# A change to a kernel

A Trainium2 kernel in Tile. Each change is traced through the code before it is run; then its result is given, and at the end why.

## The inputs

The reference program's inputs, by name, type and shape:

~~~text
L0_attn_x: float32 [16, 1024, 256]
L0_attn_ln_gamma: float32 [256]
L0_attn_ln_beta: float32 [256]
L0_attn_Wq: float32 [256, 256]
L0_attn_bq: float32 [256]
L0_attn_Wk: float32 [256, 256]
L0_attn_bk: float32 [256]
L0_attn_Wv: float32 [256, 256]
L0_attn_bv: float32 [256]
L0_attn_Wo: float32 [256, 256]
L0_attn_bo: float32 [256]
L0_ffn_combine_weights: float32 [2048, 8]
L0_ffn_top_idx: int32 [512, 8]
L0_ffn_W1: float32 [8, 256, 1024]
L0_ffn_b1: float32 [8, 1024]
L0_ffn_W2: float32 [8, 1024, 256]
L0_ffn_b2: float32 [8, 256]
L0_c: float32 [16, 256]
L0_wmod: float32 [256, 1536]
~~~

## The kernel

This version passes the check below. Parts that the changes do not touch are left out, as marked.

~~~python
from contextlib import ExitStack
import numpy as np
import concourse.bass as bass
import concourse.tile as tile
from concourse import mybir
from concourse.bass import ts
from concourse.masks import make_identity
from concourse._compat import with_exitstack
F32 = mybir.dt.float32
BF16 = mybir.dt.bfloat16
F32R = mybir.dt.float32r
I32 = mybir.dt.int32
# ... lines 13 to 15 left out
P = 128
# ... lines 17 to 46 left out
):
    nc = tc.nc
    B, L, D = x.shape
    H = 16
    DH = D // H
    KC = D // P
    NT = L // P
    GH = 4
    NG = H // GH
    W = 32
    QC = 512
    QW = 256
    NC = L // QC
    TC = QC // P
    scale = 1.0 / float(np.sqrt(DH))
    const = ctx.enter_context(tc.tile_pool(name="const", bufs=1))
    dram = ctx.enter_context(tc.tile_pool(name="dram", bufs=1, space=bass.MemoryType.DRAM))
    ident = const.tile([P, P], F32, name="ident")
    make_identity(nc, ident)
    eps = const.tile([P, NT], F32, name="eps")
    nc.vector.memset(eps, EPS)
    mhalf = const.tile([P, NT], F32, name="mhalf")
    nc.vector.memset(mhalf, -0.5)
    C, E = top_idx.shape
    NCT = C // P
    N = combine.shape[0]
    shift = L.bit_length() - 1
    assert L == 1 << shift
# ... lines 75 to 83 left out
            out_offset=None,
            in_=table,
            in_offset=bass.IndirectOffsetOnAxis(ap=index, axis=0),
        )
    mod_a = dram.tile([B, 3 * D], F32, name="mod_a")
    mod_b = dram.tile([B, 2 * D], F32, name="mod_b")
    mod_g = dram.tile([B, D], F32, name="mod_g")
    mod_c = dram.tile([B, 3 * D], F32, name="mod_c")
# ... lines 92 to 105 stand in the diff
    NF = FF // P
    def big_tile(shape, name):
        return big.tile(shape, F32, name=name, tag="x")
    def weights_1(e):
        X[e]["w1"] = big_tile([P, KC, FF], f"w1_{e}")
        nc.sync.dma_start(out=X[e]["w1"], in_=W1[e].rearrange("(k p) f -> p k f", p=P))
    def weights_2(e):
        X[e]["w2"] = big_tile([P, NF, D], f"w2_{e}")
        nc.sync.dma_start(out=X[e]["w2"], in_=W2[e].rearrange("(k p) d -> p k d", p=P))
    def first_mod():
        X[0]["mod"] = big_tile([P, NCT, 2 * D], "modg_0")
    def rows_mod(e, t):
        gather(X[e]["mod"][:, t, :], mod_b[:, :], bidx[:, t, e : e + 1])
    with ExitStack() as actx:
        wts = actx.enter_context(tc.tile_pool(name="wts", bufs=1))
        ps_s = actx.enter_context(tc.tile_pool(name="ps_s", bufs=6, space=bass.MemoryType.PSUM))
        ps_1 = actx.enter_context(tc.tile_pool(name="ps_1", bufs=1, space=bass.MemoryType.PSUM))
        two = actx.enter_context(tc.tile_pool(name="two", bufs=2))
        wk = actx.enter_context(tc.tile_pool(name="wk", bufs=2))
        S = [dict() for _ in range(B)]
        def load_x(b):
            S[b]["x"] = big_tile([P, NT, D], f"x_{b}")
            for half in range(NC):
                nc.sync.dma_start(
                    out=S[b]["x"][:, ts(half, TC), :],
                    in_=x[b, ts(half, QC), :].rearrange("(t p) d -> p t d", p=P),
                )
        def load_mod(b):
            S[b]["mod"] = two.tile([P, 3, D], F32, name=f"mod_{b}", tag="mod", bufs=4)
            nc.sync.dma_start(
                out=S[b]["mod"].rearrange("p a d -> p (a d)"),
# ... lines 137 to 141 left out
        def spare(tag, name):
            return wk.tile([P, QC], F32, name=name, tag=tag)
        c_sb = wts.tile([P, KC, B], F32, name="c_sb")
        sg = wts.tile([P, KC, B], F32, name="sg")
        wm = [wk.tile([P, GH, QC], F32, name=f"wm{k}", tag="p", bufs=3) for k in range(KC)]
        wm = [t.rearrange("p g q -> p (g q)") for t in wm]
        mod = wk.tile([P, GH, QC], F32, name="mod", tag="p", bufs=3).rearrange("p g q -> p (g q)")
# ... lines 149 to 151 left out
        wo_sb = wts.tile([P, KC, D], F32, name="wo_sb")
# ... lines 153 to 156 left out
        cosT = wts.tile([P, L], F32, name="cosT")
        sinT = wts.tile([P, L], F32, name="sinT")
# ... lines 159 to 163 left out
        def modulation(half):
# ... lines 165 to 167 left out
            for n in range(2):
                ps = ps_s.tile([P, QC], F32, name=f"pmod{half}_{n}", tag="s")
# ... lines 170 to 178 left out
            sc, g = m3[:, D : 2 * D], m3[:, 2 * D : 3 * D]
# ... lines 180 to 193 left out
        def tables():
            for dst, tab, o in ((cosT, tabs[0], 0), (sinT, tabs[1], 1)):
                for c in range(NC):
                    wide = spare("rot10", f"wide_{o}_{c}").rearrange("p (t q) -> p t q", q=P)
# ... lines 198 to 216 left out
        def indices():
            nc.sync.dma_start(out=idx, in_=top_idx.rearrange("(t p) e -> p t e", p=P))
            nc.vector.tensor_single_scalar(bidx, idx, shift, ALU.arith_shift_right)
            nc.vector.tensor_scalar_min(widx, idx, float(N - 1))
            nc.vector.tensor_copy(idxf, idx)
            ptok = ps_1.tile([NCT * E, P], F32, name="ptok", tag="misc")
            nc.tensor.transpose(ptok, idxf.rearrange("p t e -> p (t e)"), ident)
            tok = wts.tile([NCT * E, P], F32, name="tok")
            nc.scalar.copy(tok, ptok)
            nc.sync.dma_start(out=tok_d[:, :], in_=tok)
        v_tiles = [
            wts.tile([P, NT, H * VW + W - VW], F32, name=f"v_pad{n}", tag=f"v_pad{n}") for n in range(2)
# ... lines 229 to 233 left out
        ops_d = [dram.tile([2, H, DH, L], F32, name=f"ops{n}", tag=f"ops{n}") for n in range(2)]
        def constants():
            nc.gpsimd.memset(dmask, 0.0)
            nc.gpsimd.affine_select(
# ... lines 238 to 242 left out
                pattern=[[-1, P]],
                channel_multiplier=1,
            )
            one = spare("rot11", "one")[:GH, :]
            nc.vector.memset(one, 1.0)
            for n in range(RING):
                nc.vector.memset(q_ring[n], 0.0)
                nc.gpsimd.memset(k_ring[n], 0.0)
                nc.sync.dma_start(
                    out=k_ring[n][DH::W, :].rearrange("h (c t) -> h c t", c=NC),
                    in_=one[:, None, :].to_broadcast([GH, NC, QC]),
                )
            for t in v_tiles:
                nc.gpsimd.memset(t, 0.0)
                nc.vector.memset(
# ... lines 258 to 264 stand in the diff
            def stat(of, i):
                if i == 0:
# ... lines 267 to 280 stand in the diff
                if u == 0:
                    mine["n"] = wk.tile([P, TC], F32, name=f"nmr_{of}_{b}_{half}", tag="nmr")
                    nc.vector.scalar_tensor_tensor(mine["n"], mine["mean"], -1.0, mine["r"], ALU.mult, ALU.mult)
                h = s["h", half]
                for i in (2 * u, 2 * u + 1):
                    nc.scalar.activation(
                        h[:, i, :],
                        s["x"][:, half * TC + i, :] if of == "x" else h[:, i, :],
                        AF.Identity,
                        bias=mine["n"][:, i : i + 1],
                        scale=mine["r"][:, i : i + 1],
                    )
            def row(n):
                return (bo_bc[:, None, :] if n is None else s["mod"][:, n : n + 1, :]).to_broadcast([P, 2, D])
            def turn(u, n, op):
                h = s["h", half][:, ts(u, 2), :]
                passes.tensor_tensor(h, h, row(n), op)
            def rest(u, n, op):
                if n is None and u == 0 and b > 0:
                    mine["rest"] = wk.tile([P, TC, D], F32, name=f"r_{b}_{half}", tag="r", bufs=1)
                elif n is None and u == 0:
                    if half == 0:
                        s["rest"] = big_tile([P, NT, D], "r_0")
                    mine["rest"] = s["rest"][:, ts(half, TC), :]
                r = mine["rest"][:, ts(u, 2), :]
                (passes if n is None else nc.gpsimd).tensor_tensor(r, s["h", half][:, ts(u, 2), :] if n is None else r, row(n), op)
# ... lines 307 to 312 stand in the diff
                + [("v", lambda u=u: norm("x", u)) for u in range(2)]
                + [("g", lambda u=u: turn(u, 1, ALU.mult)) for u in range(2)]
                + [("g", lambda u=u: turn(u, 0, ALU.add)) for u in range(2)]
                + [("v", lambda i=i: stat("h", i)) for i in range(TC)]
                + [("g", lambda: whole("h"))]
                + [("g", lambda u=u: rest(u, None, ALU.add)) for u in range(2)]
                + [("v", lambda u=u: norm("h", u)) for u in range(2)]
                + [("g", lambda u=u: rest(u, 2, ALU.mult)) for u in range(2)]
                + [("g", lambda u=u: onto(u)) for u in range(2)]
            )
        def step_xT(b, half, k):
            s = S[b]
            if k == 0:
                s["xnT", half] = wk.tile([P, KC, QC], F32, name=f"xnT_{b}_{half}", tag="xnT")
# ... lines 327 to 329 left out
            else:
                pt = ps_1.tile([P, TC, P], F32, name=f"ptx_{b}_{half}_{k}", tag="misc")
            for i in range(TC):
                nc.tensor.transpose(pt[:, i, :], s["h", half][:, i, ts(k, P)], ident)
            nc.scalar.activation(
                s["xnT", half][:, k, :],
                pt.rearrange("p t q -> p (t q)"),
                AF.Identity,
# ... lines 338 to 343 stand in the diff
            if b == 0:
                ps = ps_s.tile([P, QC], F32, name=f"pqk_{b}_{half}_{n}_{e}_{u}", tag="s")[:, :QW]
            else:
                ps = ps_1.tile([P, QW], F32, name=f"pqk_{b}_{half}_{n}_{e}_{u}", tag="misc")
            for k in range(KC):
# ... lines 349 to 355 stand in the diff
                    s["rot", e, f][:, ts(u, QW)],
                    ps,
                    bcol[:, n, e : e + 1],
                    tab[:, half * QC + u * QW : half * QC + (u + 1) * QW],
# ... lines 360 to 365 stand in the diff
            nc.gpsimd.tensor_tensor(first, first, s["rot", 1, 1], ALU.subtract)
            nc.gpsimd.tensor_tensor(second, second, s["rot", 1, 0], ALU.add)
            for o, t in ((0, first), (HD, second)):
                nc.sync.dma_start(out=ops_d[b % 2][n, :, o : o + HD, ts(half, QC)], in_=t)
        def step_v(b, t):
            pv = ps_1.tile([P, D], F32, name=f"pv_{b}_{t}", tag="misc")
            for k in range(KC):
                nc.tensor.matmul(
                    pv,
                    lhsT=S[b]["xnT", t // TC][:, k, ts(t % TC, P)],
                    rhs=wv_sb[:, k, :],
                    start=(k == 0),
                    stop=(k == KC - 1),
                )
            nc.scalar.copy(
                v_tiles[b % 2][:, t, 0 : H * VW].rearrange("p (h c) -> p h c", c=VW)[:, :, 0:DH],
                pv.rearrange("p (h d) -> p h d", d=DH),
            )
        def prepare(b):
            return (
                [[lambda half=half, k=k: step_xT(b, half, k) for k in range(KC)] for half in range(NC)],
                [
                    [
# ... lines 389 to 391 left out
                        for u in range(QC // QW)
                    ]
                    for half in range(NC)
                ],
                [[lambda half=half, n=n: step_rot(b, half, n) for n in range(2)] for half in range(NC)],
                [lambda t=t: step_v(b, t) for t in range(NT)],
            )
        def slot(b, G):
            return (b * NG + G) % RING
        def operands(b, G, half=None):
            cols = slice(0, L) if half is None else ts(half, QC)
            for n, ring in enumerate((q_ring, k_ring)):
                dst = ring[slot(b, G)]
                for h in range(GH):
                    nc.sync.dma_start(
                        out=dst[W * h : W * h + DH, cols], in_=ops_d[b % 2][n, G * GH + h, :, cols]
                    )
                if n == 0 and (b, G) != (0, 0):
                    zero = dmask[:GH, None, 0:QW].to_broadcast([GH, L // QW, QW])
                    nc.sync.dma_start(out=dst[DH::W, :].rearrange("h (c t) -> h c t", t=QW), in_=zero)
# ... lines 412 to 434 stand in the diff
                        return
                    masked = wk.tile([P, QC], F32, name=f"masked_{b}_{G}_{i}_{h}", tag="masked", bufs=1)
                    nc.vector.tensor_tensor_reduce(
                        out=masked[:, 0:w],
                        in0=sc[:, 0:w],
                        in1=dmask[:, QC - w : QC],
                        scale=-1.0,
                        scalar=mt[half][:, 0, h, i % TC : i % TC + 1] if c else -NEG,
                        op0=ALU.add,
                        op1=ALU.min,
                        accum_out=dst,
                    )
                return product, rest
            def place(half):
                n = GH * TC
                pt = ps_1.tile([n, P], F32, name=f"pm_{b}_{G}_{half}", tag="misc")
                nc.tensor.transpose(pt, mt[half][:, half].rearrange("p h t -> p (h t)"), ident)
                mr = wk.tile([n, P], F32, name=f"mr_{b}_{G}_{half}", tag="mr")
                nc.scalar.copy(mr, pt)
# ... lines 454 to 511 stand in the diff
                oT = wk.tile([P, QC], F32, name=f"oT_{b}_{G}_{c}", tag="oT")
                nc.scalar.copy(oT, acc[c])
                def turn():
                    pt = ps_1.tile([P, TC, P], F32, name=f"po_{b}_{G}_{c}", tag="misc")
                    for k in range(TC):
# ... lines 517 to 534 stand in the diff
                if b + 1 == B:
                    pt = ps_s.tile([P, QC], F32, name=f"pn_{b}_{c}_{k}", tag="s").rearrange("p (t q) -> p t q", q=P)
                else:
                    pt = ps_1.tile([P, TC, P], F32, name=f"pn_{b}_{c}_{k}", tag="misc")
                for i in range(TC):
                    nc.tensor.transpose(pt[:, i, :], s["o", c][:, i, ts(k, P)], ident)
                nc.scalar.copy(oTs[c][:, k, :], pt.rearrange("p t q -> p (t q)"))
            def out_(c, t):
                t0 = c * TC + t
                if b + 1 == B:
                    po = ps_s.tile([P, QC], F32, name=f"pw_{b}_{t0}", tag="s")[:, :D]
                else:
                    po = ps_1.tile([P, D], F32, name=f"pw_{b}_{t0}", tag="misc")
                for k in range(KC):
# ... lines 549 to 564 stand in the diff
                        )
                if t % 2 == 0 or (b, c) == (B - 1, NC - 1):
                    return
                nc.gpsimd.tensor_tensor(y, y, s["x"][:, t0 - 1 : t0 + 1, :], ALU.add)
                for dst in (rows, out):
                    nc.sync.dma_start(
                        out=dst[b * L + (t0 - 1) * P : b * L + (t0 + 1) * P, :].rearrange("(t p) d -> p t d", p=P),
                        in_=y,
                    )
# ... lines 574 to 582 stand in the diff
                want = -(-len(items) * (at - first + 1) // (last - first - 3))
                count = {"v": 0, "g": 0}
                while n < min(want, len(items)):
                    kind, item = items[n]
                    if kind == "v" and (count["g"] or count["v"] == 2) or kind == "g" and room[at] <= 0:
                        break
                    room[at] -= kind == "g"
                    count[kind] += 1
# ... lines 591 to 603 stand in the diff
        with tc.manual_schedule(engines=ORDERED | {ET.SP}):
            nc.sync.dma_start(out=c_sb, in_=cT.rearrange("(k p) b -> p k b", p=P))
            load_wm(0)
            load_x(0)
            raw = [spare("rot00", f"raw{n}").rearrange("p (k n) -> p k n", k=KC) for n in range(2)]
            tabs = [
                spare("rot01", f"tab{n}")[:, : NT * DH].rearrange("p (t d) -> p t d", d=DH) for n in range(2)
            ]
            for n, src in enumerate((Wq, Wk)):
                nc.scalar.dma_start(out=raw[n], in_=src.rearrange("(k p) n -> p k n", p=P))
            for n, src in enumerate((rope_cos, rope_sin)):
                nc.scalar.dma_start(out=tabs[n], in_=src)
            nc.scalar.activation(sg, c_sb, AF.Sigmoid)
            nc.scalar.dma_start(out=wo_sb, in_=Wo.rearrange("(k p) n -> p k n", p=P))
            nc.scalar.dma_start(out=bvc, in_=bv.rearrange("(k p) -> p k", p=P))
            nc.scalar.dma_start(out=bo_bc, in_=bo.partition_broadcast(P))
            for n, src in enumerate((bq, bk)):
# ... lines 621 to 625 left out
            hs = [steps_h(0, half) for half in range(NC)]
            turns, turned, rots, vs = prep[0]
            do(hs[0][:5])
            modulation(0)
            load_mod(0)
            do(hs[1][:5])
# ... lines 632 to 635 left out
            do(hs[0][5:7] + hs[1][5:7])
            tables()
            output_bias()
            do(hs[0][7:11] + hs[0][16:18] + hs[1][7:11] + hs[0][11:16] + hs[0][18:20])
            do(turns[0])
# ... lines 641 to 644 left out
            do(hs[1][16:18] + hs[1][11:16] + hs[1][18:20])
            for half in range(NC):
                if half:
                    do(turns[1])
                for n in range(2):
                    do(turned[half][4 * n : 4 * n + 4] + rots[half][n : n + 1])
                operands(0, 0, half)
            units, place = maxima(0, 0)
            def own(n):
                product, rest = units[n]
# ... lines 655 to 673 stand in the diff
            do(prep[1][0][0][:1])
        actx.enter_context(tc.manual_schedule(engines=ORDERED))
        for b in range(B):
            at0 = b * NG * NS
            at = lambda n, items: extra[at0 + n].extend(items)
            w = [at0 + n for n in wide]
            t = [at0 + n for n in narrow]
            each(prep[b][3][NT - 2 :], w[0:2])
# ... lines 682 to 727 stand in the diff
                    lambda e=e, t=t: gather(cw[:, e, t, :], combine[:, :], widx[:, t, e : e + 1])
                )
        behind = None
        for b in range(B):
            for G in range(NG):
# ... lines 733 to 771 stand in the diff
    fc = ctx.enter_context(tc.tile_pool(name="fc", bufs=1))
    fw = ctx.enter_context(tc.tile_pool(name="fw", bufs=2))
    fk = ctx.enter_context(tc.tile_pool(name="fk", bufs=2))
    fps = ctx.enter_context(tc.tile_pool(name="fps", bufs=2, space=bass.MemoryType.PSUM))
    ctx.enter_context(tc.manual_schedule(engines=ORDERED))
    fx = ctx.enter_context(tc.tile_pool(name="fx", bufs=4))
    b1_sb = fc.tile([P, E, NF], F32, name="b1_sb")
    tokb = fc.tile([P, NCT, E, P], F32, name="tokb")
    times = fc.tile([P, E, NCT], F32, name="times")
    mv = fc.tile([P, E, NCT, 2], F32, name="fmv")
    rstd = fc.tile([P, E, NCT], F32, name="frstd")
# ... lines 783 to 785 left out
    def rows_gate(e):
        X[e]["gate"] = fw.tile([P, NCT, D], F32, name=f"gate_{e}", tag="gate")
        for t in range(NCT):
            gather(X[e]["gate"][:, t, :], mod_g[:, :], bidx[:, t, e : e + 1])
    def rows_x(e):
        X[e]["x"] = fx.tile([P, NCT, D], F32, name=f"xg_{e}", tag="xg")
        for t in range(NCT):
            gather(X[e]["x"][:, t, :], rows[:, :], idx[:, t, e : e + 1])
    ALL = range(NCT)
    def stats(e, at=ALL):
        st = fk.tile([P, NCT, 6], F32, name=f"fst_{e}_{at[0]}", tag="fst")
        for t in at:
            nc.vector.bn_stats(st[:, t, :], X[e]["x"][:, t, :])
        for t in at:
            nc.vector.bn_aggr(mv[:, e, t, :], st[:, t, :])
    def powers(e, at=ALL):
        r = rstd[:, e, at[0] : at[-1] + 1]
        nc.gpsimd.tensor_tensor(r, mv[:, e, at[0] : at[-1] + 1, 1], eps[:, : len(at)], ALU.add)
        nc.gpsimd.tensor_tensor(r, r, mhalf[:, : len(at)], ALU.pow)
    def hidden(e, at=ALL):
        s = X[e]
        if at[0] == 0:
            s["hn"] = fk.tile([P, NCT, D], F32, name=f"hn_{e}", tag="hn")
        for t in at:
            nc.vector.tensor_scalar(
                s["hn"][:, t, :], s["x"][:, t, :], mv[:, e, t, 0:1], rstd[:, e, t : t + 1], ALU.subtract, ALU.mult
# ... lines 812 to 814 left out
        nc.vector.tensor_tensor(hn, hn, s["mod"][:, part, D : 2 * D], ALU.mult)
        nc.vector.tensor_tensor(hn, hn, s["mod"][:, part, 0:D], ALU.add)
    def turned(e, at=ALL):
# ... lines 818 to 821 left out
        for k in range(KC):
# ... lines 823 to 825 left out
            copy = nc.vector.tensor_copy if e else nc.scalar.copy
            copy(s["hT"][:, k, at[0] * P : (at[-1] + 1) * P], s["pt"][k][:, part, :].rearrange("p t q -> p (t q)"))
    def first(e):
# ... lines 829 to 847 left out
    def second(e):
        s = X[e]
        y = fk.tile([P, NCT, D], F32, name=f"fy_{e}", tag="fy")
        for t in range(NCT):
            po = fps.tile([P, D], F32, name=f"fo_{e}_{t}", tag="fo")
            for f in range(NF):
                nc.tensor.matmul(
                    po, lhsT=s["gT"][:, f, ts(t, P)], rhs=s["w2"][:, f, :], start=(f == 0), stop=(f == NF - 1)
# ... lines 856 to 881 left out
    for at in halves:
        stats(0, at)
        powers(0, at)
    for at in halves:
# ... lines 886 to 928 left out
def laid_out(inputs):
    a = {k: np.asarray(v) for k, v in inputs.items()}
    _, L, D = a["L0_attn_x"].shape
    E, FF = a["L0_ffn_b1"].shape
# ... lines 933 to 955 left out
def build(arrays):
    import concourse.bacc as bacc
    nc = bacc.Bacc("TRN2", target_bir_lowering=False, num_devices=1)
    args = [
        nc.dram_tensor(n, v.shape, mybir.dt.from_np(v.dtype), kind="ExternalInput").ap()
        for n, v in arrays.items()
    ]
    B, L, D = arrays["in_x_dram"].shape
    args.append(nc.dram_tensor("out_0_dram", (B * L, D), F32, kind="ExternalOutput").ap())
# ... lines 965 to 972 left out
~~~

## The check

Each version is built for the chip and then run in the instruction-level simulator with its race detector on. The run must end, and the outputs must be finite and agree with the reference within bounds. A version can fail by a data race, a semaphore race, a deadlock, NaN or inf, wrong values, a read of memory that it has not written, or a refusal by the build. The simulator fills memory that was never written with NaN and refuses most reads of bytes that still belong to an earlier tile. Tile gives a tile its slot at its first write; tiles of one tag take their slots in the order in which the code first writes them, while other ready work may be reordered; a deadlock over slots is found when the kernel is built.

## Change 1, to the kernel above

~~~diff
--- before.py
+++ after.py
@@ -92,14 +92,18 @@
     rows = dram.tile([B * L, D], F32, name="rows")
     VW = DH + 1
     HD = DH // 2
-    blocks = [(c, j) for c in range(NC) for j in range((c + 1) * TC)]
+    blocks = [[(c, j)] for c in range(NC) for j in range((c + 1) * TC)]
+    MAX_BLOCKS = (
+        [[(i, 0)] for i in range(TC - 1, -1, -1)]
+        + [[(i, 0)] for i in range(TC, NT)]
+        + [[(i, 1)] for i in range(NT - 1, TC - 1, -1)]
+    )
+    for units in (blocks, MAX_BLOCKS):
+        for last in (NC * TC + TC - 1, TC - 1):
+            units[last - 1] += units.pop(last)
     NS = len(blocks)
-    mid = TC
-    MAX_BLOCKS = (
-        [(i, 0) for i in range(TC - 1, -1, -1)]
-        + [(i, 0) for i in range(TC, NT)]
-        + [(i, 1) for i in range(NT - 1, TC - 1, -1)]
-    )
+    mid = TC - 1
+    PAIRS = mid - 1, NS - 1
     big = ctx.enter_context(tc.tile_pool(name="big", bufs=4))
     X = [dict() for _ in range(E)]
     FF = W1.shape[2]
@@ -258,7 +262,7 @@
                     t[:, :, 0 : H * VW].rearrange("p t (h c) -> p t h c", c=VW)[:, :, :, DH : DH + 1], 1.0
                 )
         max_d = [dram.tile([NC, GH, QC], F32, name=f"max{n}", tag=f"max{n}") for n in range(2)]
-        def steps_h(b, half):
+        def steps_h(b, half, named=False):
             s = S[b]
             mine = {}
             passes = nc.vector if (b, half) == (0, 0) else nc.gpsimd
@@ -267,14 +271,18 @@
                     mine["st"] = wk.tile([P, TC, 6], F32, name=f"st_{of}_{b}_{half}", tag="st")
                 src = s["x"][:, half * TC + i, :] if of == "x" else s["h", half][:, i, :]
                 nc.vector.bn_stats(mine["st"][:, i, :], src)
+            def moments(of):
+                mine["mv"] = wk.tile([P, TC, 2], F32, name=f"mv_{of}_{b}_{half}", tag="mv")
+                for i in range(TC):
+                    nc.vector.bn_aggr(mine["mv"][:, i, :], mine["st"][:, i, :])
+                mine["mean"] = mine["mv"][:, :, 0]
+            def power(of):
+                mine["r"] = wk.tile([P, TC], F32, name=f"rstd_{of}_{b}_{half}", tag="rstd")
+                nc.gpsimd.tensor_tensor(mine["r"], mine["mv"][:, :, 1], eps[:, :TC], ALU.add)
+                nc.gpsimd.tensor_tensor(mine["r"], mine["r"], mhalf[:, :TC], ALU.pow)
             def whole(of):
-                mv = wk.tile([P, TC, 2], F32, name=f"mv_{of}_{b}_{half}", tag="mv")
-                for i in range(TC):
-                    nc.vector.bn_aggr(mv[:, i, :], mine["st"][:, i, :])
-                mine["r"] = wk.tile([P, TC], F32, name=f"rstd_{of}_{b}_{half}", tag="rstd")
-                mine["mean"] = mv[:, :, 0]
-                nc.gpsimd.tensor_tensor(mine["r"], mv[:, :, 1], eps[:, :TC], ALU.add)
-                nc.gpsimd.tensor_tensor(mine["r"], mine["r"], mhalf[:, :TC], ALU.pow)
+                moments(of)
+                power(of)
             def norm(of, u):
                 if of == "x" and u == 0:
                     s["h", half] = wk.tile([P, TC, D], F32, name=f"h_{b}_{half}", tag="h")
@@ -307,6 +315,20 @@
             def onto(u):
                 xh = s["x"][:, half * TC + 2 * u : half * TC + 2 * u + 2, :]
                 nc.gpsimd.tensor_tensor(xh, xh, mine["rest"][:, ts(u, 2), :], ALU.add)
+            if named:
+                pieces = {f"{of}{i}": lambda of=of, i=i: stat(of, i) for of in "xh" for i in range(TC)}
+                for of in "xh":
+                    pieces[of + " moments"] = lambda of=of: moments(of)
+                    pieces[of + " power"] = lambda of=of: power(of)
+                for u in range(2):
+                    pieces[f"x norm{u}"] = lambda u=u: norm("x", u)
+                    pieces[f"scale{u}"] = lambda u=u: turn(u, 1, ALU.mult)
+                    pieces[f"shift{u}"] = lambda u=u: turn(u, 0, ALU.add)
+                    pieces[f"bias{u}"] = lambda u=u: rest(u, None, ALU.add)
+                    pieces[f"h norm{u}"] = lambda u=u: norm("h", u)
+                    pieces[f"gate{u}"] = lambda u=u: rest(u, 2, ALU.mult)
+                    pieces[f"onto{u}"] = lambda u=u: onto(u)
+                return pieces
             return (
                 [("v", lambda i=i: stat("x", i)) for i in range(TC)]
                 + [("g", lambda: whole("x"))]
@@ -338,6 +360,11 @@
                 bias=bet[:, k : k + 1],
                 scale=gam[:, k : k + 1],
             )
+        between = []
+        defer = [False]
+        def drain():
+            while between:
+                between.pop(0)()
         def step_qk(b, half, n, e, u):
             s = S[b]
             xt = s["xnT", half]
@@ -349,7 +376,7 @@
                 nc.tensor.matmul(
                     ps, lhsT=wqk[:, k, n, e, :], rhs=xt[:, k, ts(u, QW)], start=(k == 0), stop=(k == KC - 1)
                 )
-            for f, tab in enumerate((cosT, sinT)):
+            def times(f, tab):
                 if u == 0:
                     s["rot", e, f] = wk.tile([P, QC], F32, name=f"rot_{b}_{half}_{n}_{e}_{f}", tag=f"rot{e}{f}")
                 nc.vector.scalar_tensor_tensor(
@@ -360,6 +387,9 @@
                     ALU.add,
                     ALU.mult,
                 )
+            between.extend([lambda: times(0, cosT), lambda: times(1, sinT)])
+            if not defer[0]:
+                drain()
         def step_rot(b, half, n):
             s = S[b]
             first, second = s["rot", 0, 0], s["rot", 0, 1]
@@ -412,23 +442,30 @@
         def maxima(b, G):
             mt = {}
             q, k = q_ring[slot(b, G)], k_ring[slot(b, G)]
-            def block(i, c):
-                half = i // TC
+            def unit(parts):
+                half = parts[0][0] // TC
                 if half not in mt:
                     mt[half] = wk.tile([P, half + 1, GH, TC], F32, name=f"mt_{b}_{G}_{half}", tag=f"mt{half}")
-                w = min(QC, (i + 1) * P - c * QC)
+                w = [min(QC, (i + 1) * P - c * QC) for i, c in parts]
                 def product(h):
+                    i, c = parts[0]
                     sc = ps_s.tile([P, QC], F32, name=f"m_{b}_{G}_{i}_{c}_{h}", tag="s")
                     rows = slice(W * h, W * (h + 1))
-                    nc.tensor.matmul(
-                        sc[:, 0:w],
-                        lhsT=q[rows, ts(i, P)],
-                        rhs=k[rows, c * QC : c * QC + w],
-                        start=True,
-                        stop=True,
-                    )
+                    for n, (i, c) in enumerate(parts):
+                        nc.tensor.matmul(
+                            sc[:, sum(w[:n]) : sum(w[: n + 1])],
+                            lhsT=q[rows, ts(i, P)],
+                            rhs=k[rows, c * QC : c * QC + w[n]],
+                            start=True,
+                            stop=True,
+                        )
                     return sc
                 def rest(h, sc):
+                    for n, (i, c) in enumerate(parts):
+                        least(h, i, c, w[n], sc[:, sum(w[:n]) : sum(w[: n + 1])])
+                        if between and (n or len(parts) == 1):
+                            between.pop(0)()
+                def least(h, i, c, w, sc):
                     dst = mt[half][:, c, h, i % TC : i % TC + 1]
                     if c < half:
                         nc.vector.tensor_reduce(dst, sc[:, 0:w], AX.X, ALU.max, negate=True)
@@ -454,58 +491,67 @@
                 d = max_d[G % 2]
                 nc.sync.dma_start(out=d[half].rearrange("h (t p) -> (h t) p", p=P), in_=mr)
                 nc.sync.dma_start(out=q[DH::W, ts(half, QC)], in_=d[half])
-            units = [block(*u) for u in MAX_BLOCKS]
+            units = [unit(u) for u in MAX_BLOCKS]
             return units, place
         def attend(b, G):
             s = S[b]
             acc, ps = {}, {}
             q, k = q_ring[slot(b, G)], k_ring[slot(b, G)]
-            def scores(c, j):
-                q0 = max(c * QC, j * P)
-                w = (c + 1) * QC - q0
+            def spans(parts):
+                o = 0
+                for c, j in parts:
+                    q0 = max(c * QC, j * P)
+                    w = (c + 1) * QC - q0
+                    yield c, j, q0 - c * QC, o, o + w
+                    o += w
+            def scores(parts):
+                places = list(spans(parts))
+                c, j = parts[0]
+                end = places[-1][-1]
                 def product(h):
                     sc = ps_s.tile([P, QC], F32, name=f"s_{b}_{G}_{c}_{j}_{h}", tag="s")
                     rows = slice(W * h, W * (h + 1))
-                    nc.tensor.matmul(
-                        sc[:, 0:w],
-                        lhsT=k[rows, ts(j, P)],
-                        rhs=q[rows, q0 : q0 + w],
-                        start=True,
-                        stop=True,
-                    )
+                    for c_, j_, q0, o, e in places:
+                        nc.tensor.matmul(
+                            sc[:, o:e],
+                            lhsT=k[rows, ts(j_, P)],
+                            rhs=q[rows, c_ * QC + q0 : (c_ + 1) * QC],
+                            start=True,
+                            stop=True,
+                        )
                     return sc
                 def rest(h, sc):
                     if h == 0:
                         ps[c, j] = wk.tile([P, GH, QC], F32, name=f"p_{b}_{G}_{c}_{j}", tag="p", bufs=3)
                     p = ps[c, j]
-                    nc.scalar.activation(p[:, h, 0:w], sc[:, 0:w], AF.Exp, scale=scale)
-                    if h == GH - 1 and j * P >= c * QC:
+                    nc.scalar.activation(p[:, h, 0:end], sc[:, 0:end], AF.Exp, scale=scale)
+                    if h % 2 == 1 and j * P >= c * QC:
+                        mine = p[:, h - 1 : h + 1, :].rearrange("p h (n w) -> p h n w", n=2)[:, :, : len(parts), 0:P]
                         nc.gpsimd.affine_select(
-                            out=p[:, :, 0:P],
-                            in_=p[:, :, 0:P],
+                            out=mine,
+                            in_=mine,
                             compare_op=ALU.is_ge,
                             fill=0.0,
                             base=0,
-                            pattern=[[0, GH], [1, P]],
+                            pattern=[[0, 2], [0, len(parts)], [1, P]],
                             channel_multiplier=-1,
                         )
                 return product, rest
-            def values(c, j):
+            def values(parts):
                 v = v_tiles[b % 2]
-                q0 = max(c * QC, j * P)
-                w = (c + 1) * QC - q0
-                last = (c + 1) * TC - 1
-                if j == 0:
-                    acc[c] = ps_1.tile([P, QC], F32, name=f"o_{b}_{G}_{c}", tag="acc")
-                for g in range(GH):
-                    h = G * GH + g
-                    nc.tensor.matmul(
-                        acc[c][W * g : W * (g + 1), QC - w : QC],
-                        lhsT=v[:, j, h * VW : h * VW + W],
-                        rhs=ps[c, j][:, g, 0:w],
-                        start=(j == 0),
-                        stop=(j == last),
-                    )
+                p = ps[parts[0]]
+                for c, j, q0, o, e in spans(parts):
+                    if j == 0:
+                        acc[c] = ps_1.tile([P, QC], F32, name=f"o_{b}_{G}_{c}", tag="acc")
+                    for g in range(GH):
+                        h = G * GH + g
+                        nc.tensor.matmul(
+                            acc[c][W * g : W * (g + 1), q0:QC],
+                            lhsT=v[:, j, h * VW : h * VW + W],
+                            rhs=p[:, g, o:e],
+                            start=(j == 0),
+                            stop=(j == (c + 1) * TC - 1),
+                        )
             def finish(c):
                 if G == 0:
                     s["o", c] = wk.tile([P, TC, D], F32, name=f"o_{b}_{c}", tag=f"o{c}")
@@ -517,18 +563,22 @@
                         nc.tensor.transpose(pt[:, k, :], oT[:, ts(k, P)], ident)
                     p4 = pt.rearrange("p t (g c) -> p t g c", c=W)
                     rden = wk.tile([P, TC, GH], F32, name=f"rden_{b}_{G}_{c}", tag="rden")
-                    nc.vector.reciprocal(rden, p4[:, :, :, DH])
-                    nc.vector.tensor_tensor(
-                        s["o", c][:, :, G * GH * DH : (G + 1) * GH * DH].rearrange("p t (g d) -> p t g d", d=DH),
-                        p4[:, :, :, 0:DH],
-                        rden[:, :, :, None].to_broadcast([P, TC, GH, DH]),
-                        ALU.mult,
-                    )
+                    def divided():
+                        nc.vector.tensor_tensor(
+                            s["o", c][:, :, G * GH * DH : (G + 1) * GH * DH].rearrange("p t (g d) -> p t g d", d=DH),
+                            p4[:, :, :, 0:DH],
+                            rden[:, :, :, None].to_broadcast([P, TC, GH, DH]),
+                            ALU.mult,
+                        )
+                    between.extend([lambda: nc.vector.reciprocal(rden, p4[:, :, :, DH]), divided])
                 return turn
             return scores, values, finish
         def project(b):
             s = S[b]
             oTs = {}
+            def gated():
+                s["wo"] = wk.tile([P, KC, D], F32, name=f"wo_{b}", tag="wo", bufs=1)
+                nc.gpsimd.tensor_tensor(s["wo"], wo_sb, s["mod"][:, 2:3, :].to_broadcast([P, KC, D]), ALU.mult)
             def turn(c, k):
                 if k == 0:
                     oTs[c] = wk.tile([P, KC, QC], F32, name=f"onT_{b}_{c}", tag="onT")
@@ -549,16 +599,18 @@
                     nc.tensor.matmul(
                         po,
                         lhsT=oTs[c][:, k, ts(t, P)],
-                        rhs=wo_sb[:, k, :],
+                        rhs=s["wo"][:, k, :],
                         start=(k == 0),
                         stop=(k == KC - 1),
                     )
                 if t % 2 == 0:
                     s["y"] = wk.tile([P, 2, D], F32, name=f"y_{b}_{t0}", tag="y")
                 y = s["y"]
-                nc.vector.tensor_tensor(y[:, t % 2, :], po, s["mod"][:, 2, :], ALU.mult)
                 if (b, c) == (B - 1, NC - 1):
-                    nc.vector.tensor_tensor(y[:, t % 2, :], y[:, t % 2, :], s["x"][:, t0, :], ALU.add)
+                    nc.vector.tensor_tensor(y[:, t % 2, :], po, s["x"][:, t0, :], ALU.add)
+                else:
+                    nc.scalar.copy(y[:, t % 2, :], po)
+                if (b, c) == (B - 1, NC - 1):
                     for dst in (rows, out):
                         nc.sync.dma_start(
                             out=dst[b * L + t0 * P : b * L + (t0 + 1) * P, :], in_=y[:, t % 2, :]
@@ -574,9 +626,9 @@
             return [
                 ([lambda c=c, k=k: turn(c, k) for k in range(KC)], [lambda c=c, t=t: out_(c, t) for t in range(TC)])
                 for c in range(NC)
-            ]
+            ], gated
         extra = [[] for _ in range((B + 1) * NG * NS)]
-        room = [1, 1, 0, 3, 3, 3, 3, 2, 2, 1, 0, 1] * (B * NG)
+        inside = [[] for _ in range((B + 1) * NG * NS)]
         def spread(items, first, last):
             n = 0
             for at in range(first, last):
@@ -591,13 +643,35 @@
                     extra[at].append(item)
                     n += 1
             assert n == len(items), (n, len(items), first, last)
-        wide = [G * NS + n for G in range(NG) for n in range(NS) if n % TC < 2 or TC <= n < NS - 2]
+        room = [1, 1, 1, 3, 3, 3, 2, 2, 1, 1] * (B * NG)
+        wide = [G * NS + n for G in range(NG) for n in range(NS) if n not in PAIRS]
+        def steps(places):
+            return [G * NS + n for G, group in enumerate(places) for n in group]
+        QK = steps([(3, 4, 5, 6, 7), (0, 3, 4, 5, 6, 7), (0, 1, 3, 4, 5), ()])
+        ROT = steps([(7,), (5,), (2, 6), ()])
+        VALUES = steps([(8,), (1, 8), (), (1, 7, 8)])
+        OUT = steps([(), (), (6, 7, 8), (0,)]), steps([(), (), (), (3, 4, 5, 6)])
+        H_AT = (
+            "x0 0 7, x1 0 8, x2 0 9, x3 0 9, x moments 1 0, x power 1 0, x norm0 1 1, scale0 1 3, x norm1 1 4, "
+            "shift0 1 4, scale1 1 5, shift1 1 6, h0 1 7, h1 1 8, h2 1 9, h3 1 9, h moments 2 0, h power 2 0, "
+            "bias0 2 3, bias1 2 4, h norm0 2 4, gate0 2 4, h norm1 2 5, gate1 2 5, onto0 2 5, onto1 2 5",
+            "x0 1 0, x1 1 1, x2 1 2, x3 1 2, x moments 1 7, x power 1 7, x norm0 1 8, scale0 1 9, x norm1 2 1, "
+            "shift0 2 1, scale1 2 3, shift1 2 3, h0 2 7, h1 2 8, h2 2 9, h3 2 9, h moments 3 0, h power 3 0, "
+            "bias0 3 2, bias1 3 2, gate0 3 3, gate1 3 3, h norm0 3 4, h norm1 3 5, onto0 3 5, onto1 3 5",
+        )
+        def place_h(b, half, at0):
+            pieces = steps_h(b, half, named=True)
+            for entry in H_AT[half].split(", "):
+                name, G, n = entry.rsplit(" ", 2)
+                dve = name[:2] in ("x0", "x1", "x2", "x3", "h0", "h1", "h2", "h3") or name.endswith("moments")
+                (inside if dve else extra)[at0 + int(G) * NS + int(n)].append(pieces.pop(name))
+            assert not pieces, pieces.keys()
         narrow = [G * NS + n for G in range(NG) for n in (TC - 1, NS - 1)]
         def each(items, places):
             for item, n in zip(items, places, strict=True):
                 extra[n].append(item)
         prep = [prepare(b) for b in range(B)]
-        proj = [project(b) for b in range(B)]
+        proj, gated = zip(*(project(b) for b in range(B)))
         def do(items):
             for item in items:
                 (item[1] if isinstance(item, tuple) else item)()
@@ -655,19 +729,19 @@
                 tiles = [product(h) for h in range(GH)]
                 for h in range(GH):
                     rest(h, tiles[h])
-            for n in range(TC):
+            for n in range(mid):
                 own(n)
             do(hs[0][20:] + hs[1][20:])
             operands(0, 1)
             modulation(1)
             next_h = [steps_h(1, half) for half in range(NC)]
-            for n in range(TC, NS):
+            for n in range(mid, NS):
                 own(n)
-                if n == TC:
+                if n == mid:
                     place(0)
-                m = n - TC
+                m = n - mid
                 do(vs[: NT - 2][m : m + 1])
-                do(next_h[0][3 * m : 3 * m + 3])
+                do(next_h[0][4 * m : 4 * m + 4])
             place(1)
             indices()
             load(2)
@@ -682,46 +756,47 @@
             if b + 1 < B:
                 turns, turned, rots, vs = prep[b + 1]
                 each(turns[0][1:], t[0:1])
-                each(turns[1], t[1:3] if b else [at0 + NS + 2, at0 + NS + 3])
-                each(turned[0], w[2:10])
-                each(turned[1], w[10:18])
-                for rot, n in zip(rots[0] + rots[1], (w[5], at0 + NS + 3, w[13], at0 + 2 * NS + 3), strict=True):
-                    extra[n].append(rot)
-                    room[n] -= 2
-                each(vs[0:2], w[22:24])
-                each(vs[2 : NT - 2], w[24:26] + w[30:32])
+                each(turns[1], t[1:3] if b else [at0 + NS + mid - 1, at0 + NS + mid])
+                each(turned[0] + turned[1], [at0 + n for n in QK])
+                for rot, n in zip(rots[0] + rots[1], ROT, strict=True):
+                    extra[at0 + n].append(rot)
+                    room[at0 + n] -= 2
+                each(vs[: NT - 2], [at0 + n for n in VALUES])
             if b + 2 < B:
                 each(prep[b + 2][0][0][:1], t[7:8])
             if b + 1 == B:
+                at(0, [gated[b - 1]])
                 for c, (pn, pw) in enumerate(proj[b - 1]):
                     each(pn, t[2 * c : 2 * c + 2])
                     each(pw, w[8 * c + 8 : 8 * c + 12])
                 at(2, [lambda: weights_1(0), first_mod])
-                at(2 * NS + 8, [lambda: weights_2(0)])
+                at(2 * NS + mid + 4, [lambda: weights_2(0)])
                 for n in range(NCT):
                     at(NS + TC + n, [lambda n=n: rows_mod(0, n)])
                 end = at0 + 3 * NS + mid + 3
+                at(3 * NS, [gated[b]])
                 pn, pw = proj[b][0]
                 each(pn, [end, end + 1])
-                each(pw, range(end + 1, end + 5))
+                each(pw, [end + 1, end + 2, end + 3, end + 3])
             elif b > 0:
+                at(2 * NS + 4, [gated[b - 1]])
                 for c, (pn, pw) in enumerate(proj[b - 1]):
                     each(pn, t[3 + 2 * c : 5 + 2 * c])
-                    each(pw, (w[18:22], w[26:30])[c])
-                    for n in ((w[19], w[21]), (w[27], w[29]))[c]:
-                        room[n] -= 1
+                    each(pw, [at0 + n for n in OUT[c]])
             if b == 0:
                 spread(next_h[1], 0, NS + 2)
-            if b + 2 < B:
-                ends = (TC + 2, 2 * NS + 3) if b else (NS + 2, 2 * NS + 7)
-                spread(steps_h(b + 2, 0), at0 + ends[0], at0 + ends[1])
-                spread(steps_h(b + 2, 1), at0 + ends[1], at0 + NG * NS)
+            if b + 2 < B and b == 0:
+                spread(steps_h(b + 2, 0), NS + 2, 2 * NS + 6)
+                spread(steps_h(b + 2, 1), 2 * NS + 6, NG * NS)
+            elif b + 2 < B:
+                for half in range(NC):
+                    place_h(b + 2, half, at0)
             if b + 3 < B:
                 at(NG * NS - 1, [lambda b=b: load(b + 3)])
             for G in range(NG):
                 nb, nG = (b, G + 2) if G + 2 < NG else (b + 1, G + 2 - NG)
                 if nb < B:
-                    at(G * NS + 6, [lambda nb=nb, nG=nG: operands(nb, nG)])
+                    at(G * NS + (8 if nb > b and nG == 0 else 5), [lambda nb=nb, nG=nG: operands(nb, nG)])
         for e in range(E):
             for t in range(NCT):
                 extra[(B - 2) * NG * NS + e * NCT + t].append(
@@ -733,39 +808,53 @@
                 nb, nG = (b, G + 1) if G + 1 < NG else (b + 1, 0)
                 units, place = maxima(nb, nG) if nb < B else ([], None)
                 scores, values, finish = attend(b, G)
-                for n, (c, j) in enumerate(blocks):
-                    kinds = [(scores(c, j), 0)] + ([(units[n], 1)] if units else [])
+                for n, parts in enumerate(blocks):
+                    kinds = [(scores(parts), 0)] + ([(units[n], 1)] if units else [])
+                    step = (b * NG + G) * NS + n
+                    between.extend(inside[step])
                     def burst(pair):
                         made = []
                         for hh in range(2):
                             for (product, rest), other in kinds:
                                 h = 2 * (1 - pair if other else pair) + hh
                                 made.append((rest, h, product(h)))
+                        return made
+                    def finished(made):
                         for rest, h, sc in made:
                             rest(h, sc)
-                    burst(0)
+                    made = burst(0)
+                    if n == mid - 1 and behind or n == NS - 1 and units:
+                        ahead, between[:] = between[:], []
+                        turn()
+                        between.extend(ahead)
+                    finished(made)
                     if not units:
-                        burst(1)
+                        finished(burst(1))
                     if n == 0 and behind:
-                        behind[0](*blocks[-1])
+                        behind[0](blocks[-1])
                         turn = behind[1](1)
                         if behind[2]:
                             behind[2](1)
                     elif n > 0:
-                        values(*blocks[n - 1])
+                        values(blocks[n - 1])
                         if n == mid:
                             turn = finish(0)
                         if n == mid + 2 and place:
                             place(0)
                     if units:
-                        burst(1)
-                    if n == (NS - 2 if units else mid + 2) or n == 2 and behind:
+                        finished(burst(1))
+                    drain()
+                    if not units and n == mid + 2:
                         turn()
-                    for item in extra[(b * NG + G) * NS + n]:
+                        drain()
+                    defer[0] = bool(units) and n in (0, NS - 4, NS - 3)
+                    for item in extra[step]:
                         item()
+                    defer[0] = False
                 behind = values, finish, place
-        behind[0](*blocks[-1])
+        behind[0](blocks[-1])
         behind[1](1)()
+        drain()
         for items in proj[B - 1][1]:
             for item in items:
                 item()
~~~

### Trace

1. The diff, hunk by hunk.
- `blocks` and `MAX_BLOCKS` hold lists of parts and four units are merged. `NS`, `mid` and `PAIRS` follow.
- `steps_h` gains `named`, and `whole` is split into `moments` and `power`.
- `between`, `defer` and `drain` appear. `step_qk` queues its two `times` calls (tags `rot{e}{f}`, PSUM tag `misc` or `s`).
- `maxima` and `scores` put two products in one `ps_s` bank. The mask now covers two heads at a time, and `values` walks `spans`.
- `finish` queues the reciprocal and the division.
- `project` gains `gated` (tag `wo`, bufs=1). `out_` copies on ScalarE.
- Tables `room`, `wide`, `QK`, `ROT`, `VALUES`, `OUT` and `H_AT` place the extras.
- The prologue and the main loop are re-indexed.

2. Block lists. `each(pn, t[...])` with two strict places gives KC = 2. The 12-entry old `room` gives 12 old blocks, so NC = 2, TC = 4, NT = 8. Popping index 11 into 10 and then 3 into 2 leaves NS = 10 and mid = 3, with pairs at 2 and 9. The subscript `units[last - 1]` is read before the pop and stored at the same lower index, so nothing shifts under it. The score pair (0,2),(0,3) has widths 256 + 128 = 384, and the maxima pair (1,0),(0,0) has the same. Both fit 512 columns.

3. Does the second `start=True` in one bank spoil the first product? The Trainium skill's PSUM page says the flag clears bits and not data. Neither product accumulates further, the columns are disjoint, and both matmuls use one row tile. The data of both survive.

4. Mask and values. For a pair, heads h-1 and h are viewed as [P,2,4,128], since "n=2" on 512 columns gives n=2, w=256. The slice `[:, :, : len(parts), 0:P]` takes columns 0:128 and 256:384. The diagonal parts start at o=0 and o=256, so these are the right places. `acc[c][..., q0:QC]` gets q0 = 256 with o:e = 0:256, then q0 = 384 with 256:384. Widths agree.

5. `between` with `turn`. At n = 2, `turn` puts reciprocal and division in front of `ahead`. The two unit rests in the first burst pop one each (`n or len(parts) == 1` is true once per pair). No new `misc` write falls between, since `values` writes `acc`. With no units, `drain()` follows in the same step. Both consumers are issued in time.

6. `gated`. `wo_sb * mod[:,2]` scales output columns, and the mod row is applied across partitions as before. The operands are SBUF, legal for GpSimd. Middle batches write it at 24, with `OUT` first reading at 26. The last batch writes at 0 and again at 30, with reads at 10 to 24 and from 37. `pn` at 19, 23 and 29, 33 precedes its `pw` at 26 and 33, with `pn` appended first at 33. The bufs=1 reuse is ordered.

7. `spread` asserts. The item list is 24 long. For `next_h[1]` over steps 0 to 11, with room[7] cut to 0 by a rotation, the count runs 2, 5, 8, 11, 13, 16, 18, 20, 21, 22, 23, 24. It ends exactly complete. The calls over 12 to 25 and 26 to 39 also reach 24 by hand. `VALUES` has 6 places for 6 items, and `QK` has 5+6+5 = 16 for 16. The builder functions get past these.

8. Rotation placement. `QK` as step numbers: items 0 to 4 at 3,4,5,6,7; items 5 to 10 at 10,13,14,15,16,17; items 11 to 15 at 20,21,23,24,25. `ROT` is 7, 15, 22, 26. The prologue's `turned[half][4 * n : 4 * n + 4] + rots[half][n : n + 1]` shows four items per rotation, u innermost. Each rotation must therefore come after item 4k+3 and before the `times` of item 4k+4, because the dictionary key is only `s["rot", e, f]`, without half or n.

9. First rotation, step 7. Item 3 was deferred at n = 6 and popped in step 7's first burst. Item 4 runs first in step 7's extras, but n = 7 is NS - 3, so `defer[0]` is true and its `times` wait. `step_rot` then reads the tiles of items 0 to 3. This one is sound, through the deferral.

10. Second rotation, step 15. Does the same protection hold? n = 5, and the deferral covers only `n in (0, NS - 4, NS - 3)`, that is 0, 6, 7. `each(turned[0] + turned[1], ...)` appends item 8 to `extra[15]` before the loop appends `rots[0][1]`. Item 8 is the first of half 1: n=0, u=0. With `defer[0]` false it calls `drain()` at once, and `times` executes `if u == 0: s["rot", e, f] = wk.tile(...)`, writing only `ts(0, QW)`, columns 0:256. Lines 389 to 391 are left out, but the four-item slices and the innermost `u` fix item 8 as u=0, and under e before u as e=0.

11. Next, `step_rot(1, 0, 1)` executes `first, second = s["rot", 0, 0], s["rot", 0, 1]`. These now name the fresh half-1 tiles, with columns 256:512 written by nobody until item 9 at step 16. `nc.gpsimd.tensor_tensor(first, first, s["rot", 1, 1], ALU.subtract)` reads the whole [P, 512] tile. The slot of tag `rot00` was used earlier, so those bytes belong to an earlier tile. Python call order fixes this; no scheduling choice repairs it.

12. Third rotation, step 22. Item 12 sits at 21, n = 1, not deferred, and also has u = 0. Its new tile replaces the one of half 1, n = 0 before the rotation. The same fault recurs. The fourth, at 26, follows item 15 at 25 and is sound. The old placement had rotations at 7, 15, 19, 27 with item 4 at 8 and item 8 at 16, always before the next group.

13. Rest, briefly. `H_AT` keeps `bias` before `h norm` on the same half, and `gate` works on the separate `rest` tile, so its order against `h norm` is free. The `wo` growth is 2 KiB; the total cannot be formed from the printed lines.

14. Weighing. The misplaced rotations are certain on every schedule, and met while batch 0 prepares batch 1. Wrong operands would also give wrong values, but the read of the unwritten right half comes first. The forecast is a refused read of bytes the new `rot` tile never wrote.

Verdict before the run: it reads memory that it has not written, or goes out of bounds (chance of passing: 5 in 100).

### Result

The version read memory that it had not written, or went out of bounds.

~~~text
RuntimeError: Attempt to read data for sbuf tensor rot_1_1_0_0_0_1591 (id: 244) accessed memory that's potentially conflicting with
  - rot_1_0_0_0_0_992 (line 381, id: 171)
~~~

## Trying a fix

Steps 10 to 12 found this: rot_1_1_0_0_0 is the u=0 tile of item 8, read whole while its right half still belongs to rot_1_0_0_0_0. Each rotation must precede the next group's first item; that means reordering the lists and moving item 12 off step 21.

~~~diff
--- before.py
+++ after.py
@@ -648,5 +648,5 @@
         def steps(places):
             return [G * NS + n for G, group in enumerate(places) for n in group]
-        QK = steps([(3, 4, 5, 6, 7), (0, 3, 4, 5, 6, 7), (0, 1, 3, 4, 5), ()])
+        QK = steps([(3, 4, 5, 6, 7), (0, 3, 4, 5, 6, 7), (0, 2, 3, 4, 5), ()])
         ROT = steps([(7,), (5,), (2, 6), ()])
         VALUES = steps([(8,), (1, 8), (), (1, 7, 8)])
@@ -758,8 +758,8 @@
                 each(turns[0][1:], t[0:1])
                 each(turns[1], t[1:3] if b else [at0 + NS + mid - 1, at0 + NS + mid])
-                each(turned[0] + turned[1], [at0 + n for n in QK])
                 for rot, n in zip(rots[0] + rots[1], ROT, strict=True):
                     extra[at0 + n].append(rot)
                     room[at0 + n] -= 2
+                each(turned[0] + turned[1], [at0 + n for n in QK])
                 each(vs[: NT - 2], [at0 + n for n in VALUES])
             if b + 2 < B:
~~~

Rotations now run at 7, 15, 22 and 26, ahead of items 4, 8 and 12, while items 3, 7, 11 and 15 have had their `times` issued by then. `ROT` and `room` keep their values, so the `spread` counts stand. New is item 12's `misc` tile at step 22, after `turn` has been drained. A later fault hidden by this one remains the main risk. Chance of passing: 85 in 100.

The patched version passed the check.

The pass confirms that the new order feeds each rotation its own tiles; the patched version was not run on a chip. "Each rotation must precede the next group's first item" is too strong: step 9's rotation followed item 4 safely, since only that item's `times` rebinds the key. The patch cures the fault, delaying item 12 by one step. Keying `s["rot", e, f]` by `half` and `n` would also do by the code. Neither hunk was run alone; by the code both are needed, since the first alone leaves item 8 ahead of the rotation at 15, and the second alone leaves item 12 at 21.

## Why change 1 failed

A rotation has to read its tiles after its own group's last `times` and before the next group's first one rebinds the shared key, in Python call order. Before the change the placement kept this: 7 before 8, 15 before 16, 19 before 20. By the code, a chip would be harmed: it would rotate stale and mismatched tiles and send them to `ops_d` as half 0, n=1 (not run).

The trace in hindsight. The forecast was right, and steps 8, 10 and 11 decided it. Two details are false. Step 4 gives the view of the two heads as [P,2,4,128], but `rearrange("p h (n w) -> p h n w", n=2)` on 512 columns gives [P,2,2,256]; the columns it then names, 0:128 and 256:384, are right. Step 11 has the right half written by item 9 at step 16, but n=6 is deferred, so that item's `times` are issued in step 17. Step 10 infers part of what the left-out lines 389 to 391 hold; the message, naming e=0, f=0 of half 1, n=0, supports it. The failing run stopped before step 12's second occurrence at 22 and does not test it, but the code bears it out, and the patched version removes it too. The failing result alone does not settle steps 3 to 6, though the patched version keeps those lines and passes.

To carry over. When a change moves deferred or scheduled pieces that share a Python dictionary entry, list the step of every rebind and every read, in the order in which they are called, deferral included, and check that each read finds its own group's tile fully written.
